# A change to a kernel

A Trainium2 kernel in raw Bass. Each change is traced through the code before it is run; then its result is given, and at the end why.

## The inputs

From the reference program:

~~~python
kernel_name = 'mk_decoder_preln_d1_seqx_r8_1f55f2'
~~~

The reference program's inputs, by name, type and shape:

~~~text
x: float32 [4, 256, 256]
ctx_512: float32 [4, 1601, 64]
L0_attn_wq: float32 [2048, 256]
L0_attn_wk: float32 [512, 256]
L0_attn_wv: float32 [512, 256]
L0_attn_wo: float32 [256, 2048]
L0_xattn_Wq: float32 [256, 256]
L0_xattn_Wkv_expand: float32 [512, 64]
L0_xattn_Wout: float32 [256, 256]
L0_ffn_w_gate: float32 [256, 1024]
L0_ffn_w_up: float32 [256, 1024]
L0_ffn_w_down: float32 [1024, 256]
~~~

## The kernel

This version passes the check below. Parts that the changes do not touch are left out, as marked.

~~~python
from contextlib import ExitStack
import numpy as np
import concourse.bass as bass
from concourse import mybir
ALU = mybir.AluOpType
ACT = mybir.ActivationFunctionType
AX = mybir.AxisListType
F32 = mybir.dt.float32
F32R = mybir.dt.float32r
BF16 = mybir.dt.bfloat16
P = 128
B, S, D = 4, 256, 256
KT = D // P
TT = S // P
H, KV, HD = 32, 8, 64
R = H // KV
HALF = HD // 2
WIN = 32
QB = 32
NQB = S // QB
WK = QB + WIN
PAIRS = KV // 2
GROUPS = KV // 4
QG = GROUPS * R
RG = QG + GROUPS
XH, XD, L = 16, 16, 64
HG = XH * XD // P
HPT = P // XD
XU0, XU1 = 4, 8
XU = XU0 + XU1
WCHUNKS = 8
LATE = 4
WARM = 9
SWAPPED = {2: 2, 4: 3, 6: 2}
UNITS = NQB + XU
FF = 1024
FC = FF // (4 * P)
EPS = 1e-5
MASKED = -1.0e37
LAG_T, LAG_V = 3, 4
V_BLOCKS = 16 * 2 * 2 * (P // QB)
ND = 4
NPT = 4
HEAD = 3
X_FILL = {1: 0, 3: 1, 5: 2, 7: 3, 9: 4, 12: 5}
OUT0_AT = 10
BANK_S, BANK_PT, BANK_O, BANKS_M = 0, 2, 4, (6, 7, 5)
NM = 3
NF = 3
NEXT_USES = [("ln1", 0), ("k0", 1), ("k1", 2), ("q0", 0), ("q1", 1), ("q2", 2), ("q3", 0), ("v0", 1), ("q4", 2), ("v1", 0),
             ("q5", 1), ("q6", 2), ("q7", 0), ("xk", 1), ("xv", 2)]
USES = [("wo0", 0), ("ln1", 1), ("v0", 1), ("wo1", 0), ("ln20", 2), ("xq0", 1), ("v1", 2), ("k0", 1), ("ln21", 0),
        ("k1", 2), ("xq1", 0), ("q0", 1), ("q1", 2), ("q2", 0), ("q3", 1), ("q4", 2), ("out0", 0), ("q5", 1), ("out1", 0),
        ("q6", 2), ("q7", 1), ("ln3", 0), ("xk", 2), ("xv", 1), ("down", 0)]
FFN_USES = [f"{w}{c}{j}" for c in range(FC) for j in range(2) for w in ("gate", "up")]
ORDER = [(u, None, k) for u, k in NEXT_USES]
ORDER += [(u, b, k) for b in range(B) for u, k in USES if b + 1 < B or u not in dict(NEXT_USES)]
PLACE = {(u, b): (k, sum(o[2] == k for o in ORDER[:n])) for n, (u, b, k) in enumerate(ORDER)}
FFN_ORDER = [(u, b) for b in range(B) for u in FFN_USES]
def ring_use(name, b):
    if name in FFN_USES:
        n = FFN_ORDER.index((name, b))
        return NM + n % NF, n // NF
    return PLACE[name, b]
def cross_heads(j):
    if j < XU0:
        return [HPT * (j // 2) + j % 2 + 2 * k for k in range(4)]
    j -= XU0
    return [HPT * (j // 4) + 4 * (j % 2) + j // 2 % 2 + 2 * k for k in range(2)]
def build(nc, x, ctxT, wqk, wv, wo, xwq, xwk, xwv, xwo, wgu, wd, trig, masks, ident, rowmask, out):
    es = ExitStack()
    with es:
        def sb(name, shape, dt=F32):
            return es.enter_context(nc.sbuf_tensor(name, shape, dt))
        def sem(name):
            return es.enter_context(nc.semaphore(name))
# ... lines 77 to 81 left out
        xwv_sb = sb("xwv_sb", [L, D])
# ... lines 83 to 111 left out
        v_sb = sb("v_sb", [P, TT, KV * HD])
        vb = sb("vb", [P, P // QB, TT, PAIRS, HD])
        prob = sb("prob", [P, ND, 512])
        mask_f = prob[:, 0, 0:2 * WK + P]
        warm = prob[:, 1, 0:P]
# ... lines 117 to 120 left out
        ctx_sb = sb("ctx_sb", [L, S])
# ... lines 122 to 124 left out
        with nc.sbuf_tensor("work", [P, 16, S], F32) as work:
            pass
        q4 = sb("q4", [P, 2 * TT, HPT // 2, HG, P], F32R)
        k4 = sb("k4", [P, HPT // 2, 2, HG, S], F32R)
# ... lines 129 to 134 left out
        ps = es.enter_context(nc.psum_tensor("ps", [P, 8, 512], F32))
# ... lines 136 to 141 left out
        s_wk = sem("s_wk")
        s_wq = [sem(f"s_wq{k}") for k in range(QG // 2)]
        s_wv = sem("s_wv")
        s_wrest = [sem(f"s_w{n}") for n in ("wo", "xattn", "d")]
# ... lines 146 to 149 left out
        s_xres = sem("s_xres")
        s_ctx = sem("s_ctx")
        s_zero = sem("s_zero")
        s_cbf = sem("s_cbf")
        s_filled = [sem(f"s_filled{k}") for k in range(NM + NF)]
        s_drained = [sem(f"s_drained{k}") for k in range(NM + NF)]
        s_stats = sem("s_stats")
        s_mom = sem("s_mom")
        s_power = sem("s_power")
        s_var = sem("s_var")
        s_rstd = sem("s_rstd")
        s_xn = sem("s_xn")
        s_sums = sem("s_sums")
        s_kd = sem("s_kd")
        s_vb = sem("s_vb")
        s_x3hi = sem("s_x3hi")
        s_wraw = [sem(f"s_wraw{k}") for k in range(WCHUNKS // 2)]
        s_whi = sem("s_whi")
        s_wlo = sem("s_wlo")
        s_score = sem("s_score")
        s_max = sem("s_max")
        s_sub = sem("s_sub")
        s_exp = sem("s_exp")
        s_sum = sem("s_sum")
        s_inv = sem("s_inv")
        s_norm = sem("s_norm")
        s_tr = sem("s_tr")
# ... lines 177 to 192 left out
        kx = nc.dram_tensor("kx", (2, P, HG * S), F32, kind="Internal").ap()
        qx = nc.dram_tensor("qx", (2, TT, P, HG * P), F32, kind="Internal").ap()
        def bank(name, b):
            k, _ = ring_use(name, b)
            return ps[:, BANKS_M[k] if k < NM else BANK_PT + k - NM, :]
        def half_banks(name, b):
            return bank(name, b).rearrange("p (t n) -> p t n", t=2)
        def quarter_banks(name, b):
            return bank(name, b).rearrange("p (t n) -> p t n", t=4)
        def wait_filled(eng, name, b):
            k, n = ring_use(name, b)
            eng.wait_ge(s_filled[k], n + 1)
        def wait_drained(eng, name, b):
            k, n = ring_use(name, b)
            eng.wait_ge(s_drained[k], n + 1)
        def before(b):
            return b - 1 if b else None
        def filled(name, b):
            return s_filled[ring_use(name, b)[0]]
        def drained(name, b):
            return s_drained[ring_use(name, b)[0]]
        def free_ring(eng, n):
            if (n - 3) % RG < GROUPS:
                eng.wait_ge(s_kd, GROUPS * ((n - 3) // RG) + (n - 3) % RG + 1)
            else:
                eng.wait_ge(s_sums, n - 2)
        flat = lambda w: w.rearrange("p k w c n -> p (k w c n)")
        hi_c = [flat(wgu_hi[:])[:, c * wcols:(c + 1) * wcols] for c in range(WCHUNKS)]
        lo_c = [flat(wgu_lo[:])[:, c * wcols:(c + 1) * wcols] for c in range(WCHUNKS)]
        block = es.enter_context(nc.Block())
        @block.sync
        def _(sp):
            def v_blocks(b):
                for t in range(TT):
                    wait_drained(sp, f"v{t}", b)
                for j in range(P // QB):
                    for own in range(2):
                        at = (j + own) // (P // QB)
                        for e in range(2):
                            src = v_sb[j * QB:(j + 1) * QB, 0:TT - at, :].rearrange("p t (c e d) -> p (t c) e d", e=2, d=HD)
                            to = 64 * e + WIN * (1 - own)
                            dst = vb[to:to + QB, (j + own) % (P // QB), at:]
                            sp.dma_start(dst.rearrange("p t c d -> p (t c) d"), src[:, :, e, :]).then_inc(s_vb, 16)
            def cross_keys(n):
                wait_drained(sp, "xk", n - 2 if n > 1 else None)
                for part in range(2):
                    sp.dma_start(kx[part], k2p[part][:].bitcast(F32).rearrange("p g s -> p (g s)")).then_inc(s_kx, 16)
                sp.wait_ge(s_kx, 32 * n)
                for e in range(2):
                    for c in range(4):
                        sp.dma_start(k4[64 * e + c:64 * e + 64:4, :, e].rearrange("p i g s -> p i (g s)").bitcast(F32),
                                     kx[c // 2].rearrange("(i e d) n -> e d i n", e=2, d=XD)[e]).then_inc(s_k4, 16)
            def cross_queries(b, t):
                n = TT * b + t + 1
                wait_drained(sp, f"xq{t}", b)
# ... lines 248 to 250 left out
                if b:
                    wait_filled(sp, "down", b - 1)
                else:
                    sp.wait_ge(s_wlo, WCHUNKS)
                for c in range(4):
                    sp.dma_start(q4[c::4, t].bitcast(F32).rearrange("p i g n -> p i (g n)"),
                                 qx[c % 2, t].rearrange("(i m) n -> m i n", m=2 * XD)).then_inc(s_q4[t], 16)
            def load_x(b):
                return x[b].rearrange("(t p) d -> p t d", p=P)
            sp.dma_start(x_ln[:, 0], load_x(0)[:, 0]).then_inc(s_xfirst, 16)
            sp.dma_start(x_ln[:, 1], load_x(0)[:, 1]).then_inc(s_xln, 16)
            sp.dma_start(ident_sb[:], ident).then_inc(s_ident, 16)
            for g in (QG, QG + 1):
                sp.dma_start(wqk_sb[:, :, g], wqk[:, :, g]).then_inc(s_wk, 16)
            sp.dma_start(trig_sb[:], trig).then_inc(s_trig, 16)
            sp.dma_start(rowmask_sb[:], rowmask).then_inc(s_rows, 16)
            for g in range(0, QG, 2):
                if g == QG // 2:
                    sp.dma_start(wv_sb[:], wv).then_inc(s_wv, 16)
                sp.dma_start(wqk_sb[:, :, g:g + 2], wqk[:, :, g:g + 2]).then_inc(s_wq[g // 2], 16)
            sp.dma_start(mask_f, masks).then_inc(s_masks, 16)
            sp.dma_start(xwk_sb[:], xwk).then_inc(s_xkv, 16)
            sp.dma_start(xwv_sb[:], xwv).then_inc(s_xkv, 16)
            sp.dma_start(ctx_sb[:], ctxT[0]).then_inc(s_ctx, 16)
            sp.dma_start(x_res[:], load_x(0)).then_inc(s_xres, 16)
            for c in range(WCHUNKS // 2):
                sp.dma_start(raw[:, 2 * c:2 * c + 2, :].rearrange("p c n -> p (c n)"),
                             flat(wgu)[:, 2 * c * wcols:(2 * c + 2) * wcols]).then_inc(s_wraw[c], 16)
            sp.dma_start(wo_sb[:], wo).then_inc(s_wo, 16)
            sp.dma_start(xwq_sb[:], xwq).then_inc(s_xw, 16)
            sp.dma_start(xwo_sb[:], xwo).then_inc(s_xw, 16)
            sp.wait_ge(s_zero, 2)
            v_blocks(None)
            sp.dma_start(wd_sb[:], wd).then_inc(s_wd, 16)
            sp.wait_ge(s_xn, TT)
            sp.dma_start(x_ln[:], load_x(1)).then_inc(s_xln, 16)
            wait_filled(sp, "xv", None)
            sp.dma_start(ctx_sb[:], ctxT[1]).then_inc(s_ctx, 16)
            cross_keys(1)
            for b in range(B):
                if b + 2 < B:
                    sp.wait_ge(s_xn, TT * (3 * b + 2))
                    sp.dma_start(x_ln[:], load_x(b + 2)).then_inc(s_xln, 16)
                for t in range(TT):
                    cross_queries(b, t)
                if b + 1 < B:
                    v_blocks(b)
                if b + 2 < B:
                    wait_filled(sp, "xv", b)
                    sp.dma_start(ctx_sb[:], ctxT[b + 2]).then_inc(s_ctx, 16)
                if b + 1 < B:
                    cross_keys(b + 2)
# ... lines 303 to 309 left out
        def _(pe):
            def claim(name, b):
                k, n = ring_use(name, b)
                if n:
                    pe.wait_ge(s_drained[k], n)
            def transpose_norm(name, b, n):
                claim(name, b)
                o = half_banks(name, b)
                for t in range(TT):
                    mm = transpose_tile(o[:, :, t * P:(t + 1) * P], t, n)
                mm.then_inc(filled(name, b), 1)
            def transpose_tile(o, t, n):
                pe.wait_ge(s_xn, TT * (n - 1) + t + 1)
                for k in range(KT):
                    mm = pe.transpose(o[:, k, :], xn[:, t, k * P:(k + 1) * P], ident_sb[:])
                return mm
            def rope_group(name, b, g, halves=(0, 1)):
                if 0 in halves:
                    claim(name, b)
                o = half_banks(name, b)
                for half in halves:
                    for k in range(KT):
                        mm = pe.matmul(o[:, half, :], wqk_sb[:, k, g, half, :], xnT[:, 0, k, :],
                                       start=(k == 0), stop=(k == KT - 1))
                if 1 in halves:
                    mm.then_inc(filled(name, b), 1)
            def v_tile(name, b, t):
                claim(name, b)
                for k in range(KT):
                    mm = pe.matmul(bank(name, b), xnT[:, 0, k, t * P:(t + 1) * P], wv_sb[:, k, :],
                                   start=(k == 0), stop=(k == KT - 1))
                mm.then_inc(filled(name, b), 1)
            def unit_scores(b, i):
                u = UNITS * b + i
                if u >= 2:
                    if i < 2:
                        pe.wait_ge(s_exp, u - 1)
                    elif i < NQB + 2:
                        pe.wait_ge(s_sub, NQB * b + i - 1)
                    else:
                        pe.wait_ge(s_exp, u - 1)
                o = ps[:, BANK_S + i % 2, :]
                if i < NQB:
                    if i == 0:
                        pe.wait_ge(s_sums, RG * (b + 1))
                        pe.wait_ge(s_kd, GROUPS * (b + 1))
                    at = 0 if i == 0 else WK
                    pe.matmul(o, ident_bf[:], mask_sb[:, at:at + WK].unsqueeze(1).broadcast_to([P, KV, WK]),
                              start=True, stop=False, skip_group_check=True)
                    for p in range(PAIRS):
                        mm = pe.matmul(o[:, p * P:(p + 1) * P], qs[:, p, i].rearrange("p r s -> p (r s)"),
                                       kd[:, p, :, i * QB:i * QB + WK], start=False, stop=(p == PAIRS - 1),
                                       skip_group_check=True)
                else:
                    j = i - NQB
                    if j == 0:
                        pe.wait_ge(s_k4, 128 * (b + 1))
                        pe.wait_ge(s_q4[0], 64 * (b + 1))
                    if j == XU0:
                        pe.wait_ge(s_q4[1], 64 * (b + 1))
                    tile = 0 if j < XU0 else 1
                    heads = cross_heads(j)
                    n, g, keys = len(heads), heads[0] // HPT, (tile + 1) * P
                    pairs = [h % HPT // 4 * 2 + h % 2 for h in heads[::2]]
                    pe.matmul(o.rearrange("p (g k) -> p g k", g=n)[:, :, tile * P:keys], ident_bf[:],
                              mask_sb[:, 2 * WK:].unsqueeze(1).broadcast_to([P, n, P]), start=True, stop=False,
                              skip_group_check=True)
                    for k, pair in enumerate(pairs):
                        mm = pe.matmul(o[:, 2 * k * keys:2 * (k + 1) * keys], q4[:, tile, pair, g, :],
                                       k4[:, pair, :, g, 0:keys], start=False, stop=(2 * k + 2 == n),
                                       skip_group_check=True)
                mm.then_inc(s_score, 1)
            def ffn_banks_free(b):
                for use in FFN_USES[-NF:]:
                    wait_drained(pe, use, b - 1)
            def unit_transpose(b, i):
                u = UNITS * b + i
                pe.wait_ge(s_norm, u + 1)
                if b and i < 2:
                    ffn_banks_free(b)
                if u >= 2:
                    pe.wait_ge(s_pT, u - 1)
                for c in range(4):
                    mm = pe.transpose(ps[:, BANK_PT + i % 2, c * P:(c + 1) * P],
                                      prob[:, i % ND, c * P:(c + 1) * P], ident_sb[:])
                mm.then_inc(s_tr, 1)
            def unit_values(b, i):
                u = UNITS * b + i
                pe.wait_ge(s_pT, u + 1)
                pT_i = pT[:, i % NPT, :].rearrange("p (c n) -> p c n", c=4)
                if i == 0:
                    pe.wait_ge(s_vb, V_BLOCKS * (b + 1))
                    wait_drained(pe, "xk" if b else "xv", before(b))
                    if b:
                        pe.wait_ge(s_o2T, TT * b)
                else:
                    pe.wait_ge(s_oT, NQB * b + i)
                for p in range(PAIRS):
                    for e in range(2):
                        half, at = slice(64 * e, 64 * e + 64), 64 * (p % 2)
                        mm = pe.matmul(ps[at:at + 64, BANK_O + e, p // 2 * P:(p // 2 + 1) * P],
                                       vb[half, i % (P // QB), i // (P // QB), p, :], pT_i[half, p, :],
                                       start=True, stop=True, skip_group_check=True)
                mm.then_inc(s_av, 1)
            def cross_values(b, units):
# ... lines 415 to 417 left out
                if j == 0:
                    wait_drained(pe, "xv", before(b))
                    pe.wait_ge(s_oT, NQB * (b + 1))
                if j == XU0:
                    pe.wait_ge(s_o2T, TT * b + 1)
                tile = 0 if j < XU0 else 1
                for kt in range(tile + 1):
                    for i in units:
                        pT_i = pT[:, i % NPT, :].rearrange("p (c n) -> p c n", c=4)
                        for k, h in enumerate(cross_heads(i - NQB)):
                            quad = h % HPT // 2
                            o = ps[32 * quad:32 * quad + 32, BANK_O, :].rearrange("p (g s) -> p g s", g=HG)
                            mm = pe.matmul(o[:, h // HPT, tile * P:(tile + 1) * P], v2z[:, kt, h, :],
                                           pT_i[:, k * (tile + 1) + kt, :], start=(h % 2 == 0 and kt == 0),
                                           stop=(h % 2 == 1 and kt == tile), skip_group_check=True)
                mm.then_inc(s_av, len(units))
            def window_out(b, t, pair):
                use = f"wo{t}"
                if pair == 0:
                    claim(use, b)
                    pe.wait_ge(s_oT, NQB * b + NQB // TT * (t + 1))
                    if b == 0 and t == 0:
                        pe.wait_ge(s_wo, 16)
                for r in range(R):
                    mm = pe.matmul(half_banks(use, b)[:, 0, :], window_o[t][:, pair, r, :],
                                   wo_sb[:, pair, r, :], start=(pair == 0 and r == 0),
                                   stop=(pair == PAIRS - 1 and r == R - 1))
                if pair == PAIRS - 1:
                    mm.then_inc(filled(use, b), 1)
            def latent_kv(b, n):
                pe.wait_ge(s_ctx, 16 * n)
                claim("xk", b)
                for g in range(HG):
                    mm = pe.matmul(half_banks("xk", b)[:, g, :], xwk_sb[:, g * P:(g + 1) * P], ctx_sb[:],
                                   start=True, stop=True)
                mm.then_inc(filled("xk", b), 1)
                claim("xv", b)
                for t in range(TT):
                    mm = pe.matmul(half_banks("xv", b)[:, t, :], ctx_sb[:, t * P:(t + 1) * P], xwv_sb[:],
                                   start=True, stop=True)
                mm.then_inc(filled("xv", b), 1)
            def cross_norm(b, t, n):
                claim(f"ln2{t}", b)
                if t == 0:
                    pe.wait_ge(s_oT, NQB * (b + 1))
                transpose_tile(quarter_banks(f"ln2{t}", b)[:, 0:KT, :], t, n).then_inc(filled(f"ln2{t}", b), 1)
            def cross_q(b, t):
                claim(f"xq{t}", b)
                wait_drained(pe, f"ln2{t}", b)
                if b == 0 and t == 0:
                    pe.wait_ge(s_xw, 16 * 2)
                for g in range(HG):
                    for k in range(KT):
                        mm = pe.matmul(quarter_banks(f"xq{t}", b)[:, g, :], xwq_sb[:, k, g * P:(g + 1) * P],
                                       xnT[:, 1, k, t * P:(t + 1) * P], start=(k == 0), stop=(k == KT - 1))
                mm.then_inc(filled(f"xq{t}", b), 1)
            def cross_out(b, t):
                pe.wait_ge(s_o2T, TT * b + t + 1)
                claim(f"out{t}", b)
                for g in range(HG):
                    mm = pe.matmul(half_banks(f"out{t}", b)[:, 0, :], o2T[:, g, t * P:(t + 1) * P],
                                   xwo_sb[:, g, :], start=(g == 0), stop=(g == HG - 1))
                mm.then_inc(filled(f"out{t}", b), 1)
            def gate_up(b, c, j):
                for w, name in enumerate(("gate", "up")):
                    use = f"{name}{c}{j}"
                    claim(use, b)
                    by_hi = [(wp, x3_hi, k, m) for m in range(2) for k in range(KT) for wp in (wgu_hi, wgu_lo)]
                    by_lo = [(wgu_hi, x3_lo, k, m) for m in range(2) for k in range(KT)]
                    for n, (wp, xp, k, m) in enumerate(by_hi + by_lo):
                        if xp is x3_lo and use == "gate00":
                            wait_drained(pe, "ln3", b)
                        mm = pe.matmul(half_banks(use, b)[:, m, :], wp[:, k, w, c * 4 + 2 * j + m, :],
                                       xp[:, k, :], start=(n == 0), stop=(xp is x3_lo and k == KT - 1),
                                       skip_group_check=True)
                    mm.then_inc(filled(use, b), 1)
            def down(b, c):
                if c == 0:
                    claim("down", b)
                    if b == 0:
                        pe.wait_ge(s_wd, 16)
                for j in range(4):
                    pe.wait_ge(s_kept, 4 * (FC * b + c) + j + 1)
                    for t in range(TT):
                        mm = pe.matmul(half_banks("down", b)[:, t, :], hidden[:, c, j, t * P:(t + 1) * P],
                                       wd_sb[:, c * 4 + j, :], start=(c == 0 and t == 0 and j == 0),
                                       stop=(c == FC - 1 and j == 3), skip_group_check=True)
                if c == FC - 1:
                    mm.then_inc(filled("down", b), 1)
            def batch(b, more):
                for i in range(HEAD, NQB + LAG_V):
# ... lines 509 to 519 left out
                if more:
                    wait_drained(pe, "ln1", b)
                    v_tile("v0", b, 0)
                window_out(b, 1, pair=0)
# ... lines 524 to 529 left out
                    v_tile("v1", b, 1)
# ... lines 531 to 535 left out
                for i in range(XU + LAG_V):
                    if i in X_FILL and more:
                        rope_group(f"q{X_FILL[i]}", b, X_FILL[i])
                    if i < XU:
# ... lines 540 to 543 left out
                    if 0 <= k < XU0:
                        cross_values(b, [NQB + k])
                    elif k >= XU0 and k % 2:
                        cross_values(b, [NQB + k - 1, NQB + k])
                    if i == OUT0_AT:
                        cross_out(b, 0)
                cross_out(b, 1)
                if more:
                    rope_group("q6", b, 6)
                    rope_group("q7", b, 7)
                transpose_norm("ln3", b, 3 * b + (4 if more else 3))
                if b == 0:
                    pe.wait_ge(s_wlo, WCHUNKS)
                pe.wait_ge(s_x3hi, b + 1)
                for c in range(FC):
                    for j in range(2):
                        gate_up(b, c, j)
                if more:
                    unit_scores(b + 1, 0)
                    latent_kv(b, b + 2)
                down(b, 0)
                if more:
                    unit_scores(b + 1, 1)
                    unit_scores(b + 1, 2)
                down(b, 1)
            pe.wait_ge(s_warm, 1)
            for _ in range(WARM):
                pe.matmul(ps[:, BANK_O, 0:P], warm, warm, start=True, stop=True)
            pe.wait_ge(s_ident, 16)
            transpose_norm("ln1", None, 1)
            wait_drained(pe, "ln1", None)
            pe.wait_ge(s_wk, 16 * GROUPS)
            rope_group("k0", None, QG)
            rope_group("k1", None, QG + 1)
            for g in range(QG):
                pe.wait_ge(s_wq[g // 2], 16)
                rope_group(f"q{g}", None, g)
                if g == QG // 2 - 1:
                    pe.wait_ge(s_wv, 16)
                    v_tile("v0", None, 0)
                if g == QG // 2:
                    v_tile("v1", None, 1)
            pe.wait_ge(s_xkv, 16 * 2)
            latent_kv(None, 1)
            pe.wait_ge(s_cbf, 2)
            pe.wait_ge(s_zero, 2)
            for i in range(HEAD):
                unit_scores(0, i)
            for b in range(B):
                batch(b, b + 1 < B)
        @block.vector
        def _(dve):
            def row_moments(src, which, n, t, addend=None, b=None):
                m = TT * (n - 1) + t + 1
                if addend:
                    use = f"{addend}{t}"
                    wait_filled(dve, use, b)
                    dve.tensor_tensor(src[:, t, :], half_banks(use, b)[:, 0, :], src[:, t, :], ALU.add)\
                       .then_inc(drained(use, b), 1)
                    wait_drained(dve, use, b)
                dve.bn_stats(stats[:, which, t, :], src[:, t, :]).then_inc(s_stats, 1)
                dve.wait_ge(s_stats, m)
                dve.bn_aggr(moments[:, which, t, :], stats[:, which, t, :]).then_inc(s_mom, 1)
                dve.wait_ge(s_mom, m)
                dve.tensor_scalar(vareps[:, which, t:t + 1], moments[:, which, t, 1:2], EPS, None,
                                  ALU.add).then_inc(s_var, 1)
            def normalise(src, which, n, t, prior=None):
                dve.wait_ge(s_rstd, TT * (n - 1) + t + 1)
                if prior:
                    wait_filled(dve, *prior)
                dve.tensor_scalar(xn[:, t, :], src[:, t, :], moments[:, which, t, 0:1],
                                  rstd[:, which, t:t + 1], ALU.subtract, ALU.mult).then_inc(s_xn, 1)
            def rope_group(name, b, n):
                wait_filled(dve, name, b)
                if n > 2:
                    free_ring(dve, n)
                src = half_banks(name, b)
                t = rope[:, (n - 1) % 2]
                dve.tensor_tensor(t[:, 0], src, trig_sb[:, 0:1, :].broadcast_to([P, 2, S]), ALU.mult)
                for at in (0, 64):
                    here = slice(64 - at, P - at)
                    ins = dve.tensor_tensor(t[at:at + 64, 1], src[here],
                                            trig_sb[here, 1:2, :].broadcast_to([64, 2, S]), ALU.mult)
                ins.then_inc(drained(name, b), 1)
# ... lines 628 to 636 left out
            def unit_shape(i):
                return dict(g=8 if i < NQB else (4 if i - NQB < XU0 else 2))
            def unit_max(b, i):
# ... lines 640 to 643 left out
                if i >= NQB:
                    dve.tensor_reduce(mx[:, i % ND, 0:g], src, AX.X, ALU.max, negate=True).then_inc(s_max, 1)
                    return
                dve.tensor_reduce(mx[:, i % ND, 0:g], src, AX.X, ALU.max).then_inc(s_max, 1)
                dve.wait_ge(s_max, u + 1)
                if u >= ND:
# ... lines 650 to 693 left out
            def add_out(b):
                wait_filled(dve, "down", b)
                dve.tensor_tensor(x_res[:], half_banks("down", b), x_res[:], ALU.add)\
                   .then_inc(drained("down", b), 1)
            def queries_rest(b, t):
                dve.wait_ge(s_q2hi, TT * b + t + 1)
                dve.scalar_tensor_tensor(q2p[1][:, t], quarter_banks(f"xq{t}", b)[:, 0:HG, :], XD ** -0.5,
                                         q2p[0][:, t].bitcast(F32), ALU.mult, ALU.subtract)\
                   .then_inc(drained(f"xq{t}", b), 1)
            def keys_rest(b):
# ... lines 704 to 707 left out
                dve.tensor_tensor(k2p[1][:], half_banks("xk", b), k2p[0][:].bitcast(F32), ALU.subtract)\
                   .then_inc(drained("xk", b), 1)
            def next_group(name, b, k):
                rope_group(name, b, RG * (b + 1) + k)
            def batch(b, more):
                for i in range(HEAD, NQB + LAG_V):
                    if i < NQB:
                        unit_max(b, i)
                    if i <= NQB:
                        unit_sum(b, i - 1)
                if more:
                    dve.wait_ge(s_xln, 16 * (b + 2))
                    for t in range(TT):
                        row_moments(x_ln, 0, 3 * b + 2, t)
                    for t in range(TT):
                        normalise(x_ln, 0, 3 * b + 2, t, ("ln3", b - 1) if b else ("ln1", None))
                dve.wait_ge(s_xres, 16 * (b + 1))
                n = 3 * b + (3 if more else 2)
                for t in range(TT):
                    row_moments(x_res, 1, n, t, "wo", b)
                    normalise(x_res, 1, n, t, ("ln1", b) if more else ("ln3", b - 1))
                    if t == 0:
                        queries_rest(b, 0)
                if more:
                    next_group("k0", b, 1)
                    next_group("k1", b, 2)
                queries_rest(b, 1)
                for i in range(XU + LAG_V):
                    if i < XU:
                        unit_max(b, NQB + i)
                    if 1 <= i <= XU:
                        unit_sum(b, NQB + i - 1)
                    if i in X_FILL and more:
                        next_group(f"q{X_FILL[i]}", b, 3 + X_FILL[i])
                    if i == OUT0_AT + 1:
                        row_moments(x_res, 2, n + 1, 0, "out", b)
                    if i == OUT0_AT + 2:
                        normalise(x_res, 2, n + 1, 0, ("ln21", b))
                row_moments(x_res, 2, n + 1, 1, "out", b)
                normalise(x_res, 2, n + 1, 1)
                if more:
                    next_group("q6", b, 9)
                dve.wait_ge(s_x3hi, b + 1)
                dve.tensor_tensor(x3_lo[:], half_banks("ln3", b), x3_hi[:].bitcast(F32), ALU.subtract)\
                   .then_inc(drained("ln3", b), 1)
                if more:
                    next_group("q7", b, 10)
                for j in range(2):
                    chunk_values(b, 0, j)
                sparsify(b, 0)
                for j in range(2):
                    chunk_values(b, 1, j)
                if more:
                    unit_max(b + 1, 0)
                sparsify(b, 1)
                if more:
                    keys_rest(b)
                    for i in range(1, HEAD):
                        unit_max(b + 1, i)
                        unit_sum(b + 1, i - 1)
                add_out(b)
            dve.memset(warm, 0.0).then_inc(s_warm, 1)
            dve.memset(kd[:, :, :, 0:WIN], 0.0)
            dve.memset(v2z[:], 0.0).then_inc(s_zero, 1)
            for t in range(TT):
                dve.wait_ge((s_xfirst, s_xln)[t], 16)
# ... lines 774 to 794 left out
        def _(pool):
            def inverse_root(which, n, tiles=range(TT)):
                for t in tiles:
                    pool.wait_ge(s_var, TT * (n - 1) + t + 1)
                    pool.tensor_tensor(rstd[:, which, t:t + 1], vareps[:, which, t:t + 1], power[:],
                                       ALU.pow).then_inc(s_rstd, 1)
            def rope_sums(name, b, n):
                wait_drained(pool, name, b)
                g = int(name[1:])
                t = rope[:, (n - 1) % 2]
                if name[0] == "q":
                    to = qs[:, 2 * (g // R):2 * (g // R) + 2, :, g % R, :]
                    cos, sin = (t[:, k].rearrange("p c (u s) -> p c u s", s=QB) for k in (0, 1))
                else:
                    to = cos = t[:, 0]
                    sin = t[:, 1]
                pool.tensor_tensor(to, cos, sin, ALU.add).then_inc(s_sums, 1)
            def unit_norm(b, i):
                u = UNITS * b + i
                g = 8 if i < NQB else (4 if i - NQB < XU0 else 2)
                pool.wait_ge(s_inv, u + 1)
                p = prob[:, i % ND, :].rearrange("p (g k) -> p g k", g=g)
                pool.tensor_tensor(p, p, inv[:, i % ND, 0:g].unsqueeze(2).broadcast_to([P, g, 512 // g]),
                                   ALU.mult).then_inc(s_norm, 1)
            def split_weights(c):
                pool.wait_ge(s_whi, c + 1)
                pool.tensor_tensor(lo_c[c], raw[:, c, :], hi_c[c].bitcast(F32), ALU.subtract)\
                    .then_inc(s_wlo, 1)
            def next_group(b, name, k):
                rope_sums(name, b, RG * (b + 1) + k)
            def batch(b, more):
                for i in range(NQB):
                    unit_norm(b, i)
                    if b == 0 and i >= LATE:
                        split_weights(i - LATE)
                if more:
                    inverse_root(0, 3 * b + 2)
                if b == 0:
                    for c in range(NQB - LATE, WCHUNKS):
                        split_weights(c)
                n = 3 * b + (3 if more else 2)
                inverse_root(1, n, (0,))
                inverse_root(1, n, (1,))
                if more:
                    next_group(b, "k0", 1)
                    next_group(b, "k1", 2)
                for i in range(XU + LAG_V):
                    if 1 <= i <= XU:
                        unit_norm(b, NQB + i - 1)
                    if i in X_FILL and more:
                        next_group(b, f"q{X_FILL[i]}", 3 + X_FILL[i])
                    if i == OUT0_AT + 1:
                        inverse_root(2, n + 1, (0,))
                inverse_root(2, n + 1, (1,))
                if more:
                    next_group(b, "q6", 9)
                    next_group(b, "q7", 10)
            pool.memset(power[:], -0.5).then_inc(s_power, 1)
            pool.memset(vb[:, 0, 0], 0.0)
            pool.wait_ge(s_power, 1)
            inverse_root(0, 1)
            pool.memset(k4[:].bitcast(F32), 0.0).then_inc(s_zero, 1)
            for g in range(GROUPS):
                rope_sums(f"k{g}", None, g + 1)
            for g in range(QG):
                rope_sums(f"q{g}", None, GROUPS + g + 1)
            for b in range(B):
                batch(b, b + 1 < B)
        @block.scalar
        def _(act):
            def copy_norm(name, b, which):
                wait_filled(act, name, b)
                act.activation(xnT[:, which], half_banks(name, b), ACT.Copy)\
                   .then_inc(drained(name, b), 1)
            def v_copy(name, b, t):
                wait_filled(act, name, b)
                act.activation(v_sb[:, t, :], bank(name, b), ACT.Copy).then_inc(drained(name, b), 1)
            def keys(G, n):
                act.wait_ge(s_sums, n)
                for e in range(2):
                    ins = act.activation(kd[:, 2 * G:2 * G + 2, e, WIN:], rope[:, (n - 1) % 2, 0], ACT.Copy,
                                         scale=rowmask_sb[:, HPT + e:HPT + e + 1])
                ins.then_inc(s_kd, 1)
            def swap_halves(name, b, g):
                wait_filled(act, name, b)
                earlier = [h for h in SWAPPED if h < g and SWAPPED[h] == SWAPPED[g]]
                if earlier:
                    wait_drained(act, f"q{earlier[-1]}", b)
                for at in (0, 64):
                    to = prob[at:at + 64, SWAPPED[g], :].rearrange("p (c s) -> p c s", c=2)
                    ins = act.activation(to, half_banks(name, b)[64 - at:P - at], ACT.Copy, scale=-1.0)
                ins.then_inc(s_swap, 1)
            def cross_norm(b, t):
                wait_filled(act, f"ln2{t}", b)
                act.activation(xnT[:, 1, :, t * P:(t + 1) * P], quarter_banks(f"ln2{t}", b)[:, 0:KT, :], ACT.Copy)\
                   .then_inc(drained(f"ln2{t}", b), 1)
            def cross_queries(b, t):
                wait_filled(act, f"xq{t}", b)
                act.activation(q2p[0][:, t], quarter_banks(f"xq{t}", b)[:, 0:HG, :], ACT.Copy,
                               scale=XD ** -0.5).then_inc(s_q2hi, 1)
            def unit_exp(b, i):
                u = UNITS * b + i
                if i < NQB:
                    act.wait_ge(s_sub, NQB * b + i + 1)
                    act.activation(prob[:, i % ND, :], prob[:, i % ND, :], ACT.Exp, scale=HD ** -0.5)\
                       .then_inc(s_exp, 1)
                    return
                act.wait_ge(s_max, u + 1)
                act.wait_ge(s_tr, u - ND + 1)
                g = 4 if i - NQB < XU0 else 2
                k = 512 // g
                for h in range(g):
                    ins = act.activation(prob[:, i % ND, h * k:(h + 1) * k],
                                         ps[:, BANK_S + i % 2, h * k:(h + 1) * k], ACT.Exp,
                                         bias=mx[:, i % ND, h:h + 1], accum_out=total[:, i % ND, h:h + 1])
                ins.then_inc(s_exp, 1)
            def unit_pT(b, i):
                u = UNITS * b + i
                act.wait_ge(s_tr, u + 1)
                if u >= NPT:
                    act.wait_ge(s_av, u - NPT + 1)
                act.activation(pT[:, i % NPT, :], ps[:, BANK_PT + i % 2, :], ACT.Copy).then_inc(s_pT, 1)
            def unit_out(b, i):
                act.wait_ge(s_av, UNITS * b + i + 1)
                n = NQB // TT
                o = window_o[i // n][:, :, :, i % n * QB:(i % n + 1) * QB].rearrange("p (e c) r s -> p e c r s", e=2)
                act.activation(o, ps[:, BANK_O:BANK_O + 2, 0:2 * P].rearrange("p e (c r s) -> p e c r s", c=PAIRS // 2, r=R),
                               ACT.Copy).then_inc(s_oT, 1)
            def cross_outputs(b, t):
                act.wait_ge(s_av, UNITS * b + NQB + (XU0, XU)[t])
                tile = slice(t * P, (t + 1) * P)
                act.activation(o2T[:, :, tile], ps[:, BANK_O, :].rearrange("p (g s) -> p g s", g=HG)[:, :, tile],
                               ACT.Copy).then_inc(s_o2T, 1)
            def latent_kv(b):
                wait_filled(act, "xk", b)
                if b is not None:
                    act.wait_ge(s_kx, 32 * (b + 1))
                act.activation(k2p[0][:], half_banks("xk", b), ACT.Copy).then_inc(s_k2hi, 1)
                wait_filled(act, "xv", b)
                src = half_banks("xv", b).rearrange("p t (h e d) -> p t h e d", h=XH // 2, e=2)
                for e in range(2):
                    for t in range(TT):
                        ins = act.activation(v2z[:, t, e::2, e * XD:(e + 1) * XD], src[:, t, :, e, :], ACT.Copy)
                ins.then_inc(drained("xv", b), 1)
            def round_weights(c):
                act.wait_ge(s_wraw[c // 2], 16)
                act.activation(hi_c[c], raw[:, c, :], ACT.Copy).then_inc(s_whi, 1)
            def gate(b, c, j):
                use = f"gate{c}{j}"
                wait_filled(act, use, b)
                act.activation(hidden[:, c, 2 * j:2 * j + 2, :], half_banks(use, b), ACT.Silu)\
                   .then_inc(drained(use, b), 1)
            def magnitudes(b, c, j):
                wait_drained(act, f"up{c}{j}", b)
                if c:
                    act.wait_ge(s_beats, FC * b + c)
                act.activation(mag[:, 2 * j:2 * j + 2, :], hidden[:, c, 2 * j:2 * j + 2, :], ACT.Abs)\
                   .then_inc(s_mag, 1)
            def batch(b, more):
                for i in range(HEAD, NQB + LAG_V):
                    if i == NQB + LAG_V - 1 and more:
                        copy_norm("ln1", b, 0)
                    if LAG_T <= i < NQB + LAG_T:
                        unit_pT(b, i - LAG_T)
                    if i >= LAG_V:
                        unit_out(b, i - LAG_V)
                    if i < NQB:
                        unit_exp(b, i)
                if more:
                    v_copy("v0", b, 0)
                for t in range(TT):
                    cross_norm(b, t)
                    cross_queries(b, t)
                    if more:
                        if t == 0:
                            v_copy("v1", b, 1)
                        else:
                            keys(0, RG * (b + 1) + 1)
                for i in range(XU + LAG_T):
                    if i >= LAG_T:
                        unit_pT(b, NQB + i - LAG_T)
                    if i < XU:
                        unit_exp(b, NQB + i)
                    if i == 0 and more:
                        keys(1, RG * (b + 1) + 2)
                    if i == XU0 + LAG_V - 1:
                        cross_outputs(b, 0)
                cross_outputs(b, 1)
                wait_filled(act, "ln3", b)
                act.activation(x3_hi[:], half_banks("ln3", b), ACT.Copy).then_inc(s_x3hi, 1)
                for c in range(FC):
                    for j in range(2):
                        gate(b, c, j)
                    for j in range(2):
                        magnitudes(b, c, j)
                if more:
                    unit_exp(b + 1, 0)
                    latent_kv(b)
                    for i in range(1, HEAD):
                        unit_exp(b + 1, i)
                    wait_filled(act, "down", b)
            copy_norm("ln1", None, 0)
            act.wait_ge(s_rows, 16)
            for G in range(GROUPS):
                keys(G, G + 1)
            for g in SWAPPED:
                swap_halves(f"q{g}", None, g)
                if g // 2 in (1, 2):
                    v_copy(f"v{g // 2 - 1}", None, g // 2 - 1)
            for c in range(WCHUNKS):
                round_weights(c)
            act.wait_ge(s_zero, 2)
            latent_kv(None)
            for i in range(HEAD):
                unit_exp(0, i)
            for b in range(B):
                batch(b, b + 1 < B)
def constants():
    inv_freq = (1.0 / np.float32(10000.0) ** (np.arange(0, HD, 2, dtype=np.float32) / np.float32(HD)))
    angle = np.arange(S, dtype=np.float32)[:, None] * inv_freq.astype(np.float32)[None, :]
    cos, sin = np.cos(angle).T, np.sin(angle).T
    trig = np.tile(np.stack([cos, sin], axis=1), (4, 1, 1)).astype(np.float32)
    trig[P // 2:, 1] *= -1
    q, k = np.arange(QB)[:, None], np.arange(WK)[None, :]
    hidden = (k > WIN + q) | (k < q)
    first = hidden | (k < WIN)
    later = np.arange(P)[None, :] > np.arange(P)[:, None]
    masks = np.concatenate([np.tile(first, (R, 1)), np.tile(hidden, (R, 1)), later], axis=1)
    masks = np.where(masks, MASKED, 0.0).astype(np.float32)
    heads = np.arange(P)[:, None] // XD == np.arange(HPT)[None, :]
    of_pair = np.arange(P)[:, None] // QB % 2 == np.arange(2)[None, :]
    rowmask = np.concatenate([heads, of_pair], axis=1).astype(np.float32)
    return trig, masks, np.eye(P, dtype=np.float32), rowmask
def kernel(x, ctx_512, L0_attn_wq, L0_attn_wk, L0_attn_wv, L0_attn_wo, L0_xattn_Wq, L0_xattn_Wkv_expand,
# ... lines 1029 to 1031 left out
    a = np.asarray
    q = a(L0_attn_wq).reshape(GROUPS, 2, 2, R, 2, HALF, D).transpose(6, 0, 3, 1, 4, 2, 5).reshape(D, QG, 2, P)
    k = a(L0_attn_wk).reshape(GROUPS, 2, 2, 2, HALF, D).transpose(5, 0, 1, 3, 2, 4).reshape(D, GROUPS, 2, P)
    by_k = lambda w: w.reshape(KT, P, *w.shape[1:]).swapaxes(0, 1)
# ... lines 1036 to 1055 left out
    for name, v in arrays.items():
        feeds[f"in_{name}"] = np.ascontiguousarray(v)
        args[name] = nc.dram_tensor(f"in_{name}", v.shape, F32, kind="ExternalInput").ap()
    args["out"] = nc.dram_tensor("out_0", (B, S, D), F32, kind="ExternalOutput").ap()
# ... lines 1060 to 1063 left out
~~~

## The check

Each version is built for the chip and then run in the instruction-level simulator with its race detector on. The run must end, and the outputs must be finite and agree with the reference within bounds. A version can fail by a data race, a semaphore race, a deadlock, NaN or inf, wrong values, a read of memory that it has not written, or a refusal by the build. The simulator fills memory that was never written with NaN and refuses most reads of bytes that still belong to an earlier tile.

## Change 1, to the kernel above

~~~diff
--- before.py
+++ after.py
@@ -30,7 +30,7 @@
 XU = XU0 + XU1
 WCHUNKS = 8
 LATE = 4
-WARM = 9
+WARM = 10
 SWAPPED = {2: 2, 4: 3, 6: 2}
 UNITS = NQB + XU
 FF = 1024
@@ -39,6 +39,7 @@
 MASKED = -1.0e37
 LAG_T, LAG_V = 3, 4
 V_BLOCKS = 16 * 2 * 2 * (P // QB)
+V_FIRST = V_BLOCKS, 2 * V_BLOCKS - 2 * 16
 ND = 4
 NPT = 4
 HEAD = 3
@@ -47,8 +48,8 @@
 BANK_S, BANK_PT, BANK_O, BANKS_M = 0, 2, 4, (6, 7, 5)
 NM = 3
 NF = 3
-NEXT_USES = [("ln1", 0), ("k0", 1), ("k1", 2), ("q0", 0), ("q1", 1), ("q2", 2), ("q3", 0), ("v0", 1), ("q4", 2), ("v1", 0),
-             ("q5", 1), ("q6", 2), ("q7", 0), ("xk", 1), ("xv", 2)]
+NEXT_USES = [("ln1", 0), ("k0", 1), ("k1", 2), ("q0", 0), ("q1", 1), ("q2", 2), ("q3", 0), ("v0", 1), ("q4", 2), ("q5", 0),
+             ("q6", 1), ("q7", 2), ("v1", 0), ("xv", 1), ("xk", 2)]
 USES = [("wo0", 0), ("ln1", 1), ("v0", 1), ("wo1", 0), ("ln20", 2), ("xq0", 1), ("v1", 2), ("k0", 1), ("ln21", 0),
         ("k1", 2), ("xq1", 0), ("q0", 1), ("q1", 2), ("q2", 0), ("q3", 1), ("q4", 2), ("out0", 0), ("q5", 1), ("out1", 0),
         ("q6", 2), ("q7", 1), ("ln3", 0), ("xk", 2), ("xv", 1), ("down", 0)]
@@ -222,16 +223,20 @@
         block = es.enter_context(nc.Block())
         @block.sync
         def _(sp):
-            def v_blocks(b):
-                for t in range(TT):
+            def v_blocks(b, tiles=(0, TT)):
+                first, last = tiles
+                for t in range(first, last):
                     wait_drained(sp, f"v{t}", b)
                 for j in range(P // QB):
                     for own in range(2):
                         at = (j + own) // (P // QB)
+                        if first + at == TT:
+                            continue
                         for e in range(2):
-                            src = v_sb[j * QB:(j + 1) * QB, 0:TT - at, :].rearrange("p t (c e d) -> p (t c) e d", e=2, d=HD)
+                            src = v_sb[j * QB:(j + 1) * QB, first:min(last, TT - at), :]
+                            src = src.rearrange("p t (c e d) -> p (t c) e d", e=2, d=HD)
                             to = 64 * e + WIN * (1 - own)
-                            dst = vb[to:to + QB, (j + own) % (P // QB), at:]
+                            dst = vb[to:to + QB, (j + own) % (P // QB), first + at:min(last + at, TT)]
                             sp.dma_start(dst.rearrange("p t c d -> p (t c) d"), src[:, :, e, :]).then_inc(s_vb, 16)
             def cross_keys(n):
                 wait_drained(sp, "xk", n - 2 if n > 1 else None)
@@ -280,11 +285,12 @@
             sp.dma_start(xwq_sb[:], xwq).then_inc(s_xw, 16)
             sp.dma_start(xwo_sb[:], xwo).then_inc(s_xw, 16)
             sp.wait_ge(s_zero, 2)
-            v_blocks(None)
+            v_blocks(None, (0, 1))
             sp.dma_start(wd_sb[:], wd).then_inc(s_wd, 16)
+            v_blocks(None, (1, TT))
             sp.wait_ge(s_xn, TT)
             sp.dma_start(x_ln[:], load_x(1)).then_inc(s_xln, 16)
-            wait_filled(sp, "xv", None)
+            wait_filled(sp, "xk", None)
             sp.dma_start(ctx_sb[:], ctxT[1]).then_inc(s_ctx, 16)
             cross_keys(1)
             for b in range(B):
@@ -397,9 +403,12 @@
                 u = UNITS * b + i
                 pe.wait_ge(s_pT, u + 1)
                 pT_i = pT[:, i % NPT, :].rearrange("p (c n) -> p c n", c=4)
+                if b == 0 and i in (0, P // QB):
+                    pe.wait_ge(s_vb, V_FIRST[i // (P // QB)])
                 if i == 0:
-                    pe.wait_ge(s_vb, V_BLOCKS * (b + 1))
-                    wait_drained(pe, "xk" if b else "xv", before(b))
+                    if b:
+                        pe.wait_ge(s_vb, V_FIRST[1] + V_BLOCKS * b)
+                    wait_drained(pe, "xk", before(b))
                     if b:
                         pe.wait_ge(s_o2T, TT * b)
                 else:
@@ -444,18 +453,22 @@
                                    stop=(pair == PAIRS - 1 and r == R - 1))
                 if pair == PAIRS - 1:
                     mm.then_inc(filled(use, b), 1)
-            def latent_kv(b, n):
-                pe.wait_ge(s_ctx, 16 * n)
+            def latent_values(b, n=None):
+                if n:
+                    pe.wait_ge(s_ctx, 16 * n)
+                claim("xv", b)
+                for t in range(TT):
+                    mm = pe.matmul(half_banks("xv", b)[:, t, :], ctx_sb[:, t * P:(t + 1) * P], xwv_sb[:],
+                                   start=True, stop=True)
+                mm.then_inc(filled("xv", b), 1)
+            def latent_keys(b, n=None):
+                if n:
+                    pe.wait_ge(s_ctx, 16 * n)
                 claim("xk", b)
                 for g in range(HG):
                     mm = pe.matmul(half_banks("xk", b)[:, g, :], xwk_sb[:, g * P:(g + 1) * P], ctx_sb[:],
                                    start=True, stop=True)
                 mm.then_inc(filled("xk", b), 1)
-                claim("xv", b)
-                for t in range(TT):
-                    mm = pe.matmul(half_banks("xv", b)[:, t, :], ctx_sb[:, t * P:(t + 1) * P], xwv_sb[:],
-                                   start=True, stop=True)
-                mm.then_inc(filled("xv", b), 1)
             def cross_norm(b, t, n):
                 claim(f"ln2{t}", b)
                 if t == 0:
@@ -560,7 +573,8 @@
                         gate_up(b, c, j)
                 if more:
                     unit_scores(b + 1, 0)
-                    latent_kv(b, b + 2)
+                    latent_keys(b, b + 2)
+                    latent_values(b)
                 down(b, 0)
                 if more:
                     unit_scores(b + 1, 1)
@@ -571,6 +585,8 @@
                 pe.matmul(ps[:, BANK_O, 0:P], warm, warm, start=True, stop=True)
             pe.wait_ge(s_ident, 16)
             transpose_norm("ln1", None, 1)
+            for _ in range(2):
+                pe.matmul(ps[:, BANK_O, 0:P], warm, warm, start=True, stop=True)
             wait_drained(pe, "ln1", None)
             pe.wait_ge(s_wk, 16 * GROUPS)
             rope_group("k0", None, QG)
@@ -581,10 +597,10 @@
                 if g == QG // 2 - 1:
                     pe.wait_ge(s_wv, 16)
                     v_tile("v0", None, 0)
-                if g == QG // 2:
-                    v_tile("v1", None, 1)
+            v_tile("v1", None, 1)
             pe.wait_ge(s_xkv, 16 * 2)
-            latent_kv(None, 1)
+            latent_values(None, 1)
+            latent_keys(None)
             pe.wait_ge(s_cbf, 2)
             pe.wait_ge(s_zero, 2)
             for i in range(HEAD):
@@ -851,9 +867,11 @@
                     next_group(b, "q7", 10)
             pool.memset(power[:], -0.5).then_inc(s_power, 1)
             pool.memset(vb[:, 0, 0], 0.0)
+            pool.memset(k4[:, 0:2].bitcast(F32), 0.0)
             pool.wait_ge(s_power, 1)
             inverse_root(0, 1)
-            pool.memset(k4[:].bitcast(F32), 0.0).then_inc(s_zero, 1)
+            pool.wait_ge(s_xn, TT)
+            pool.memset(k4[:, 2:].bitcast(F32), 0.0).then_inc(s_zero, 1)
             for g in range(GROUPS):
                 rope_sums(f"k{g}", None, g + 1)
             for g in range(QG):
@@ -925,11 +943,12 @@
                 tile = slice(t * P, (t + 1) * P)
                 act.activation(o2T[:, :, tile], ps[:, BANK_O, :].rearrange("p (g s) -> p g s", g=HG)[:, :, tile],
                                ACT.Copy).then_inc(s_o2T, 1)
-            def latent_kv(b):
+            def latent_keys(b):
                 wait_filled(act, "xk", b)
                 if b is not None:
                     act.wait_ge(s_kx, 32 * (b + 1))
                 act.activation(k2p[0][:], half_banks("xk", b), ACT.Copy).then_inc(s_k2hi, 1)
+            def latent_values(b):
                 wait_filled(act, "xv", b)
                 src = half_banks("xv", b).rearrange("p t (h e d) -> p t h e d", h=XH // 2, e=2)
                 for e in range(2):
@@ -989,7 +1008,8 @@
                         magnitudes(b, c, j)
                 if more:
                     unit_exp(b + 1, 0)
-                    latent_kv(b)
+                    latent_keys(b)
+                    latent_values(b)
                     for i in range(1, HEAD):
                         unit_exp(b + 1, i)
                     wait_filled(act, "down", b)
@@ -999,14 +1019,18 @@
                 keys(G, G + 1)
             for g in SWAPPED:
                 swap_halves(f"q{g}", None, g)
-                if g // 2 in (1, 2):
-                    v_copy(f"v{g // 2 - 1}", None, g // 2 - 1)
-            for c in range(WCHUNKS):
+                if g == QG // 2:
+                    v_copy("v0", None, 0)
+            v_copy("v1", None, 1)
+            act.wait_ge(s_zero, 2)
+            latent_values(None)
+            latent_keys(None)
+            for c in range(WCHUNKS // 2):
                 round_weights(c)
-            act.wait_ge(s_zero, 2)
-            latent_kv(None)
             for i in range(HEAD):
                 unit_exp(0, i)
+            for c in range(WCHUNKS // 2, WCHUNKS):
+                round_weights(c)
             for b in range(B):
                 batch(b, b + 1 < B)
 def constants():
~~~

### Trace

1. Hunks in order.
 - `WARM` 9 to 10; new `V_FIRST`, two thresholds on `s_vb`.
 - `NEXT_USES`: the startup ring order, slots 0, 1, 2 on banks 6, 7, 5.
 - SP `v_blocks` takes `tiles`: slices of `v_sb` and `vb`, `s_vb`.
 - SP startup: `v_blocks` split in two around the `wd` load; the `ctx_sb` reload now waits on `xk`.
 - PE `unit_values`: new `s_vb` waits and an `xk` drain wait.
 - PE `latent_kv` split into `latent_values` and `latent_keys`; two more warm matmuls on bank 4; `v1` moved after all q groups.
 - Pool: `k4` memset in two parts, with a wait on `s_xn`.
 - ACT: `latent_kv` split; `v_copy`, `latent_*` and `round_weights` reordered.

2. Ring order. Slot 0 startup uses are ln1, q0, q3, q5, v1; slot 1: k0, q1, v0, q6, xv; slot 2: k1, q2, q4, q7, xk. PE now issues ln1, k0, k1, q0 to q3, v0, q4 to q7, v1, xv, xk, so each slot is claimed in list order. Can a claim wait on itself? q6 needs v0 drained. ACT drains v0 after `swap_halves("q4")`, and q4 needs only q2 drained. v1 needs q5 drained, by DVE. xv needs q6 drained and xk needs q7 drained. The startup DVE lines and `rope_swapped` are left out, but no printed line makes these wait on a later PE use. Closed as far as printed.

3. Bank 5. `unit_values` writes `BANK_O + e`, banks 4 and 5, and bank 5 is ring slot 2. Slot 2's last startup use was xv and is now xk. `wait_drained(pe, "xk", before(b))` names it for b = 0, and xk has slot 2 in `USES` for later b. The `vb` read does not need xv; `cross_values` still has `wait_drained(pe, "xv", before(b))` ahead of reading `v2z`.

4. Slices of `v_blocks`, TT = 2, P // QB = 4.
 - Tiles (0, 1): `at` is 1 only for j = 3, own = 1. `first + at` is then 1, so nothing is skipped: 4 x 2 x 2 = 16 DMAs, 256 on `s_vb`. Source is 0:1; destination is 0:1, or 1:2 for that one pair.
 - Tiles (1, 2): at = 1 gives `first + at == TT` and is skipped. 7 x 2 = 14 DMAs, 224. Source 1:2, destination 1:2.
 - Sum 480, and `V_FIRST[1]` = 512 - 32 = 480.
 - Each later batch adds 256, and the wait is 480 + 256b. Shapes agree on both sides, and the totals are right.

5. Which bytes does each wait cover? At b = 0, units 0 to 3 read `vb[half, i, 0]`, whose written parts come from the first group (the rest of `vb[:, 0, 0]` is the memset). Units 4 to 7 read index 1, written by both groups, behind 480. So the intended cover is right if 256 means the first group.

6. Does 256 mean the first group? SP issues the 16 DMAs, then `wd`, then the 14. Between the groups SP waits only in `wait_drained(sp, f"v{t}", b)` with t = 1. That drain is an ACT increment after copying bank 6; its chain goes to PE's `v1` matmul, then the claim on q5. PE issues `v1` well before `unit_values(0, 0)`, and neither SP nor ACT waits on `s_vb`. Nothing holds the second group until the first has landed or until PE has passed its wait for 256.

7. Could queue order still settle it? The Trainium skill on DMA says completion is not FIFO per issuing engine. It adds that two DMAs in flight on one semaphore can let a threshold pass before the earlier has landed, because the later one's engine completions fill the count. Trial: 15 of the first 16 done gives 240; one DMA of the second group done gives 256. PE leaves `pe.wait_ge(s_vb, V_FIRST[0])` and reads a `vb` block whose DMA may be pending. Other waits before unit 0's value matmuls (`s_pT`, `xk` drained) descend from scores, exponentials and latents, none from `s_vb`. So the wait for 256 can be met by different sets of increments.

8. Was this open before? Previously all 16 startup DMAs were the only ones counted up to 256. The next came from `v_blocks(0)`, behind v0 of b = 0, whose matmul PE issues after its first wait. The intermediate threshold is new. Elsewhere staged loads have separate semaphores (`s_xfirst` and `s_xln`, `s_wq[k]`, `s_wraw[k]`), while shared ones such as `s_xkv` are awaited at their total.

9. The later thresholds. 480 is the total issued until `v_blocks(0)`. That call needs the batch-0 v0 and v1 drained; PE issues them near the end of its first loop in `batch`, partly left out, after or among the late `unit_values`. `v_tile("v0", b, 0)` is printed after that loop, which places it behind unit 4's wait. For b = 1, 736 is again the total. These are unambiguous.

10. `ctx_sb`. At startup PE runs xv then xk, so `wait_filled(sp, "xk", None)` follows both readers. Inside batches keys run before values and SP still waits on `xv`, the last reader. `latent_keys(None)` has no `s_ctx` wait of its own, but PE passed it in `latent_values(None, 1)`.

11. Warm matmuls. The two extra ones write bank 4, columns 0 to 127, which no startup use but the other warm matmuls shares, and read `prob[:, 1]`, whose memset precedes `s_warm`. Startup swaps touch prob 2 and 3, and prob 1 is next written for unit 1, after PE scores issued later.

12. Pool. The first `k4` memset precedes the second on the same engine, and the `s_zero` increment sits on the second. `pool.wait_ge(s_xn, TT)` needs `rstd` from `inverse_root(0, 1)`, which stands before it, so there is no cycle. `k4` is allocated after `q4`, and `q4` alone (16 KiB) fills the released `work` size. The view for `raw` is left out.

13. ACT. `act.wait_ge(s_zero, 2)` now precedes `latent_values(None)`, the writer of `v2z`. Four `round_weights` move after `unit_exp` 0 to 2. Pool's `split_weights` waits `s_whi` per chunk, in order, inside `batch(0)`, and PE and SP wait for `s_wlo` at 8. No cycle appears.

14. Weighing. Ring order, banks, slices and totals hold. The fault is the shared `s_vb`: the wait for 256 has 480 worth of unordered increments in flight. Values would very likely be right on a normal schedule, since unit 0 comes late, but the race detector is on. It should object to this wait as a semaphore race before any wrong value is compared. The remaining doubt is whether the detector orders DMAs of one queue.

Verdict before the run: it fails with a semaphore race (chance of passing: 20 in 100).

### Result

The version failed with a semaphore race.

~~~text
SemaphoreRace: PE (I-450) waits for semaphore $142 s_vb >= 256, which can be met by SP (I-78) (incremented it to 16), SP (I-79) (incremented it to 32), SP (I-80) (incremented it to 48), SP (I-81) (incremented it to 64), SP (I-82) (incremented it to 80), SP (I-83) (incremented it to 96), SP (I-84) (incremented it to 112), SP (I-85) (incremented it to 128), SP (I-86) (incremented it to 144), SP (I-87) (incremented it to 160), SP (I-88) (incremented it to 176), SP (I-89) (incremented it to 192), SP (I-90) (incremented it to 208), SP (I-91) (incremented it to 224), SP (I-92) (incremented it to 240), SP (I-93) (incremented it to 256) and also by SP (I-92) (incremented it to 240), SP (I-93) (incremented it to 256), SP (I-96) (incremented it to 272), SP (I-97) (incremented it to 288), SP (I-98) (incremented it to 304), SP (I-99) (incremented it to 320), SP (I-100) (incremented it to 336), SP (I
~~~

## Trying a fix

Steps 6 to 8 found this fault. PE (I-450) is the wait for 256; SP I-78 to I-93 are the first group, and I-96 onward, where the cut message continues, the second. A separate semaphore for the first group separates their counts and keeps the DMAs overlapped.

~~~diff
--- before.py
+++ after.py
@@ -40,5 +40,5 @@
 LAG_T, LAG_V = 3, 4
 V_BLOCKS = 16 * 2 * 2 * (P // QB)
-V_FIRST = V_BLOCKS, 2 * V_BLOCKS - 2 * 16
+V_FIRST = V_BLOCKS, V_BLOCKS - 2 * 16
 ND = 4
 NPT = 4
@@ -164,4 +164,5 @@
         s_kd = sem("s_kd")
         s_vb = sem("s_vb")
+        s_vfirst = sem("s_vfirst")
         s_x3hi = sem("s_x3hi")
         s_wraw = [sem(f"s_wraw{k}") for k in range(WCHUNKS // 2)]
@@ -224,5 +225,5 @@
         @block.sync
         def _(sp):
-            def v_blocks(b, tiles=(0, TT)):
+            def v_blocks(b, tiles=(0, TT), done=s_vb):
                 first, last = tiles
                 for t in range(first, last):
@@ -238,5 +239,5 @@
                             to = 64 * e + WIN * (1 - own)
                             dst = vb[to:to + QB, (j + own) % (P // QB), first + at:min(last + at, TT)]
-                            sp.dma_start(dst.rearrange("p t c d -> p (t c) d"), src[:, :, e, :]).then_inc(s_vb, 16)
+                            sp.dma_start(dst.rearrange("p t c d -> p (t c) d"), src[:, :, e, :]).then_inc(done, 16)
             def cross_keys(n):
                 wait_drained(sp, "xk", n - 2 if n > 1 else None)
@@ -286,5 +287,5 @@
             sp.dma_start(xwo_sb[:], xwo).then_inc(s_xw, 16)
             sp.wait_ge(s_zero, 2)
-            v_blocks(None, (0, 1))
+            v_blocks(None, (0, 1), s_vfirst)
             sp.dma_start(wd_sb[:], wd).then_inc(s_wd, 16)
             v_blocks(None, (1, TT))
@@ -405,5 +406,5 @@
                 pT_i = pT[:, i % NPT, :].rearrange("p (c n) -> p c n", c=4)
                 if b == 0 and i in (0, P // QB):
-                    pe.wait_ge(s_vb, V_FIRST[i // (P // QB)])
+                    pe.wait_ge((s_vfirst, s_vb)[i // (P // QB)], V_FIRST[i // (P // QB)])
                 if i == 0:
                     if b:
~~~

Only the first 16 DMAs raise s_vfirst, to 256. The other 14 bring s_vb to 224, and later batches make it 224 + 256b, which the existing expression with V_FIRST[1] yields. Unit 4 has both waits behind it on PE, so the later reuse of vb and v_sb stays ordered. The risks are one more semaphore, a left-out wait on s_vb with the old totals, and a second fault that the first hid in the reordered startup. Chance of passing: 86 in 100.

The patched version passed the check.

The pass confirms that the patched version has no race that the check finds, with `s_vfirst` awaited at 256 and `s_vb` at 224 + 256b; it was not run on a chip. The patch cures the fault. By the printed lines it gives up no overlap and no part of the change; it costs one more semaphore. The forecast's risk of a left-out wait on `s_vb` with the old totals did not show. No printed line needs the same mending.

## Why change 1 failed

The rule is the Trainium skill's, on DMA: completion is not FIFO per issuing engine, and DMAs in flight on one semaphore can fill a threshold early. What protected these lines before the change was that the threshold equalled everything issued so far, and `v_blocks(0)` came behind PE's first wait.

A chip could be harmed: the skill reports stale reads from such sharing on trn2. How often that would happen here was not run.

The trace in hindsight. Steps 6 and 7 decided it, and they hold, as do the recounts of steps 4 and 9. One phrase is false: step 9 puts the batch-0 v0 and v1 "near the end of its first loop"; `v_tile("v0", b, 0)` stands after that loop, as the same step then says, and v1 later still. Step 14's doubt, whether the detector orders DMAs of one queue, is settled for this wait by the failing run: it let the second group's DMAs count towards the wait. Steps 2, 9 and 12 lean partly on left-out lines. The patched version's pass found no fault there.

To carry over. When a batch of DMAs on one semaphore is split and a wait is added for the first part's count, check whether the second part can be issued both before that wait passes and before the first part has landed; if it can, give the first part its own semaphore, or hold the second part back until the first has landed.
